# A change to a kernel

A Trainium2 kernel in raw Bass. Each change is traced through the code before it is run; then its result is given, and at the end why.

## The inputs

From the reference program:

~~~python
kernel_name = 'mk_metaformer_d4_conv_nchw512_r4_8f98a1'
~~~

The reference program's inputs, by name, type and shape:

~~~text
x: float32 [2, 128, 48, 48]
L0_conv_gn_w: float32 [128]
L0_conv_gn_b: float32 [128]
L0_conv_qkv_w: float32 [384, 128, 3, 3]
L0_conv_qkv_b: float32 [384]
L0_conv_scale: float32 [8]
L0_conv_out_w: float32 [128, 128, 3, 3]
L0_conv_out_b: float32 [128]
L0_ffn_gate_w: float32 [128, 8]
L0_ffn_w1: float32 [8, 128, 512]
L0_ffn_b1: float32 [8, 512]
L0_ffn_w2: float32 [8, 512, 128]
L0_ffn_b2: float32 [8, 128]
L0_ffn_ln_g: float32 [128]
L0_ffn_ln_b: float32 [128]
L1_conv_Wq: float32 [16, 128]
L1_conv_bq: float32 [16]
L1_conv_Wk: float32 [16, 128]
L1_conv_bk: float32 [16]
L1_conv_Wv: float32 [128, 128]
L1_conv_bv: float32 [128]
L1_ffn_Wr: float32 [128, 8]
L1_ffn_br: float32 [8]
L1_ffn_W1: float32 [8, 128, 512]
L1_ffn_b1: float32 [8, 512]
L1_ffn_W2: float32 [8, 512, 128]
L1_ffn_b2: float32 [8, 128]
L2_conv_conv_w: float32 [32, 128, 1, 1]
L2_conv_conv_b: float32 [32]
L2_conv_conv_k_w: float32 [1, 2, 1, 1]
L2_conv_conv_k_b: float32 [1]
L2_conv_conv_k2_w: float32 [1, 2, 1, 1]
L2_conv_conv_k2_b: float32 [1]
L2_conv_conv_kernel_w: float32 [25, 1, 1, 1]
L2_conv_conv_kernel_b: float32 [25]
L2_conv_conv_kernel2_w: float32 [9, 1, 1, 1]
L2_conv_conv_kernel2_b: float32 [9]
L2_conv_adap_bias: float32 [32]
L2_conv_atrous_bias: float32 [32]
L2_conv_fuse_w: float32 [128, 64, 1, 1]
L2_conv_fuse_b: float32 [128]
L2_ffn_weight: float32 [128, 128]
L2_ffn_bias: float32 [128]
L3_conv_dw_w: float32 [128, 1, 3, 3]
L3_conv_dw_b: float32 [128]
L3_conv_bn1_g: float32 [128]
L3_conv_bn1_b: float32 [128]
L3_conv_bn1_m: float32 [128]
L3_conv_bn1_v: float32 [128]
L3_conv_pw_w: float32 [128, 128, 1, 1]
L3_conv_pw_b: float32 [128]
L3_conv_bn2_g: float32 [128]
L3_conv_bn2_b: float32 [128]
L3_conv_bn2_m: float32 [128]
L3_conv_bn2_v: float32 [128]
L3_ffn_router_w: float32 [128, 8]
L3_ffn_w1: float32 [8, 128, 256]
L3_ffn_w2: float32 [8, 256, 128]
L3_ffn_w3: float32 [8, 128, 256]
~~~

## The kernel

This version passes the check below. Parts that the changes do not touch are left out, as marked.

~~~python
import concourse.bass as bass
from concourse import mybir
from concourse.alu_op_type import AluOpType as ALU
from contextlib import ExitStack
F32 = mybir.dt.float32
F32R = mybir.dt.float32r
BF16 = mybir.dt.bfloat16
I32 = mybir.dt.int32
ACT = mybir.ActivationFunctionType
AX = mybir.AxisListType
ds = bass.ds
B, C, H, W = 2, 128, 48, 48
ROWS = B * H
TR = 8
T = TR * W
NT = ROWS // TR
TB = H // TR
NTOK = ROWS * W
NC = NTOK // 128
CH = T // 128
PW = W + 2
PF = W + 4
NH, DH = 8, 16
E = 8
QY, QX = 3, 8
WY, WX = QY + 6, QX + 6
KEYS = WY * WX
NQ = QY * QX
SPI = H // QY
NBLK = W // QX
HG = NH // 2
# ... lines 32 to 35 left out
PARTS = 2
JUDGED = C + E
TILES = {top: (top * (NTOK // PARTS) + E * 127) // 128 for top in (1, 2)}
# ... lines 39 to 48 left out
class Params:
    def __init__(self, columns):
        self.at, n = {}, 0
        for name, width in columns:
            self.at[name] = (n, width)
            n += width
        self.width = n
    def __getitem__(self, name):
        return self.at[name]
PARAMS = Params([
# ... lines 59 to 61 left out
    ("gn_w", 1), ("gn_b", 1), ("qkv_b", 3), ("scale", NH), ("out_b", 1), ("ln_g", 1), ("ln_b", 1),
# ... lines 63 to 72 left out
class Stage:
    def __init__(self, nc, name):
        self.nc, self.name, self.sems, self.ctx = nc, name, [], ExitStack()
    def sb(self, name, shape, dt=F32):
        return self.ctx.enter_context(self.nc.sbuf_tensor(f"{self.name}_{name}", shape, dt))
    def ps(self, name, shape=(128, 512), dt=F32):
        return self.ctx.enter_context(self.nc.psum_tensor(f"{self.name}_{name}", list(shape), dt))
    def sem(self, name):
        s = self.nc.alloc_semaphore(f"{self.name}_{name}")
        self.sems.append(s)
        return s
# ... lines 84 to 90 left out
def rows48(ap):
    return ap.rearrange("p (r w) -> p r w", w=W)
# ... lines 93 to 96 left out
def tile(tensor, t):
    return tensor[:, ds(t * TR, TR), :]
def layer_norm(nc, P, name, X, eps, out, loads=()):
    HELD = 4
    with Stage(nc, name) as s:
# ... lines 102 to 108 left out
        rows_turned, copied, measured, step, root_in, root_out, scale_ready = map(
            s.sem, ("rows_turned", "copied", "measured", "step", "root_in", "root_out", "scale_ready"))
        normed_by_dve, normed_by_act, turned_back, stored = map(s.sem, ("normed_by_dve", "normed_by_act", "turned_back", "stored"))
        by_dve, by_act = range(CH - 1), range(CH - 1, CH)
        with nc.Block() as block:
            @block.sync
            def _(sp):
                for target, source, arrived in loads:
                    sp.dma_start(target, source).then_inc(arrived, 16)
            @block.tensor
            def _(pe):
                for t in range(NT):
# ... lines 121 to 125 left out
                for t in range(NT):
# ... lines 127 to 134 left out
            def _(act):
                act.preload_act_table(ACT.Sqrt)
                for t in range(NT):
# ... lines 138 to 143 left out
                for t in range(NT + LAG):
                    if t < NT:
# ... lines 146 to 152 left out
                    if k >= 0:
                        act.wait_ge(turned_back, k + 1)
                        act.activation(out[:, k * TR:(k + 1) * TR, :], rows48(back[k % HELD][:, 0:T]), ACT.Copy).then_inc(stored, 1)
            @block.vector
            def _(dve):
                link = Chain(dve, step)
                for t in range(NT):
# ... lines 160 to 174 left out
                for t in range(NT):
# ... lines 176 to 188 left out
def group_norm(nc, P, XN, high, low, full, weights, weights_high, weights_low, weights_loaded, tables, tables_rounded, tables_loaded, clears, cleared):
    with Stage(nc, "gn") as s:
# ... lines 191 to 197 left out
        step, moments_ready, grouped_ready, inv_ready, rstd_ready, affine_ready, weights_split, second_ready = map(
            s.sem, ("step", "moments_ready", "grouped_ready", "inv_ready", "rstd_ready", "affine_ready", "weights_split", "second_ready"))
        side_rounded = s.sem("side_rounded")
        def inside(image, b):
            return image[:, b * PW + 1:b * PW + 1 + H, 1:1 + W]
        with nc.Block() as block:
            @block.sync
            def _(sp):
                for target, source in clears:
                    sp.dma_start(target, source).then_inc(cleared, 16)
            @block.gpsimd
            def _(pool):
# ... lines 210 to 216 left out
                for rounded, given in zip(tables_rounded, tables):
                    last = pool.tensor_copy(rounded[0:1 + QY + QX, :, :], given[:, :, :])
                last.then_inc(side_rounded, 1)
                pool.wait_ge(side_rounded, 2)
                pool.tensor_scalar(tables_rounded[1][0:1, :, :], P("scale", rows=1).rearrange("p (h a) -> p h a", a=1)
                                   .broadcast_to([1, NH, NQ]), -1.0, None, ALU.mult)
# ... lines 223 to 225 left out
            def _(dve):
                link = Chain(dve, step)
                for b in range(B):
                    for t in range(TB):
                        last = dve.bn_stats(stats[:, b, t, :], XN[:, b * H + t * TR:b * H + (t + 1) * TR, :].rearrange("p r w -> p (r w)"))
# ... lines 231 to 258 left out
            def _(act):
                act.wait_ge(weights_loaded, 32)
                act.activation(weights_high, weights, ACT.Copy).then_inc(weights_split, 1)
                act.wait_ge(inv_ready, 1)
                act.activation(rstd[:, :], inv[:, :], ACT.Sqrt).then_inc(rstd_ready, 1)
                act.wait_ge(affine_ready, 1)
                act.activation(full[:, H:2 * H, :], XN[:, H:2 * H, :], ACT.Identity, bias=shift[:, 1:2], scale=gain[:, 1:2])
                act.activation(inside(high, 1), XN[:, H:2 * H, :], ACT.Identity, bias=shift[:, 1:2], scale=gain[:, 1:2]).then_inc(second_ready, 1)
def attention_layer(nc, P, high, low, wqkv_high, wqkv_low, wout, masks, query_side, V, Q, K, X):
    STRIPS = B * SPI
    UPS = NBLK // 2
    UNITS = STRIPS * UPS
    HELD = 3
    QS = 3
    with Stage(nc, "l0") as s:
        with ExitStack() as released:
            squares = [released.enter_context(nc.sbuf_tensor(f"l0_squares{m}", [128, TR, W], F32)) for m in range(2)]
            factor = [released.enter_context(nc.sbuf_tensor(f"l0_factor{m}", [128, TR, W], F32)) for m in range(2)]
        queries = [s.sb(f"queries{k}", [128, NH, 2, QY * W], F32R) for k in reversed(range(QS))][::-1]
        parts = [s.sb(f"parts{k}", [128, 2, QY * W], F32R) for k in range(2)]
        keys = [s.sb(f"keys{u}", [128, 2, 2, KEYS], F32R) for u in range(HELD)]
        values = [s.sb(f"values{u}", [128, 2, KEYS]) for u in range(HELD)]
        probs = [s.sb(f"probs{u}", [KEYS, 2, 2, HG * NQ]) for u in range(2)]
        columns = [s.sb(f"columns{u}", [KEYS, 2, 2, VA]) for u in range(2)]
        inv = [s.sb(f"inv{u}", [HG * NQ, 4]) for u in range(2)]
        own = [s.sb(f"own{u}", [HG * NQ, 4, HG]) for u in range(2)]
        normed = [s.sb(f"normed{u}", [HG * NQ, 2, C]) for u in range(2)]
        strip = [s.sb(f"strip{k}", [128, QY, W]) for k in range(2)]
        scores = [s.ps(f"scores{u}") for u in range(2)]
        turned_v = [s.ps(f"turned_v{u}") for u in range(2)]
        mixed = [s.ps(f"mixed{u}") for u in range(2)]
        turned_o = [s.ps(f"turned_o{u}") for u in range(2)]
        conv = [mixed[0], mixed[1], turned_o[0]]
        lengths = [turned_o[1], turned_v[1]]
        wout_high, wout_low = wqkv_high[:, :, 0:C], wqkv_low[:, :, 0:C]
        conv_ready, conv_used, skipped, step = map(s.sem, ("conv_ready", "conv_used", "skipped", "step"))
        squared, summed, inv_ready, factor_ready, scaled = (
            [s.sem(f"{n}{m}") for m in range(2)] for n in ("squared", "summed", "inv_ready", "factor_ready", "scaled"))
        prepared, weights_rounded, weights_split = map(s.sem, ("prepared", "weights_rounded", "weights_split"))
        zeroed = [s.sem(f"zeroed{k}") for k in range(QS)]
        queries_loaded = [s.sem(f"queries_loaded{k}") for k in range(QS)]
        parts_rounded, parts_split, keys_rounded, keys_split, values_staged = map(
            s.sem, ("parts_rounded", "parts_split", "keys_rounded", "keys_split", "values_staged"))
        scored, exped, v_turned, v_ready, mixed_ready, sums_inverted, own_ready, normed_ready, o_turned, o_stored, strip_rounded, strip_split = map(
            s.sem, ("scored", "exped", "v_turned", "v_ready", "mixed_ready", "sums_inverted", "own_ready", "normed_ready",
                    "o_turned", "o_stored", "strip_rounded", "strip_split"))
        out_ready, out_used = map(s.sem, ("out_ready", "out_used"))
        images = (Q, K, V)
        taps = lambda w_high, w_low: [(tap, w, x) for tap in range(9) for w, x in ((w_high, high), (w_high, low), (w_low, high))]
        into, out_of = taps(wqkv_high, wqkv_low), taps(wout_high, wout_low)
        HALF = 14
        def rows_of(t):
            return slice(t * TR, (t + 1) * TR)
        def corner(n):
            k = n // UPS
            return min(max(k % SPI * QY - 3, 0), H - WY) + k // SPI * H
        def last_tile(n):
            return (corner(n) + WY - 1) // TR
        def windows(image, n):
            at = n % UPS * 2
            first, second = (min(max(bx * QX - 3, 0), W - WX) for bx in (at, at + 1))
# ... lines 320 to 322 left out
            return buffer.rearrange("p g (y x) -> p g y x", x=WX)
        def strip_of(image, k):
            return image[:, k * QY:(k + 1) * QY, :].rearrange("p y x -> p (y x)")
        def variant(n, g):
            k, bx = n // UPS % SPI, n % UPS * 2 + g
            return ((k > 0) + (k == SPI - 1)) * 3 + (bx > 0) + (bx == NBLK - 1)
        def padded_rows(image, k):
            row = k // SPI * PW + k % SPI * QY + 1
            return image[:, row:row + QY, 1:1 + W]
        with nc.Block() as block:
            @block.sync
            def _(sp):
                for k in range(STRIPS):
                    if k < QS:
                        sp.wait_ge(zeroed[k], 1)
                    else:
                        sp.wait_ge(scored, (k - QS + 1) * UPS)
                    sp.wait_ge(parts_split, k + 1)
                    for h in range(NH):
                        part = slice(h * DH, (h + 1) * DH)
                        sp.dma_start(queries[k % QS][part, h, :, :].bitcast(F32), parts[k % 2][part, :, :].bitcast(F32)).then_inc(queries_loaded[k % QS], 16)
            @block.gpsimd
            def _(pool):
                def add_skip(t):
                    pool.tensor_tensor(X[:, rows_of(t), :], X[:, rows_of(t), :], V[:, rows_of(t), :], ALU.add).then_inc(skipped, 1)
                def split_queries(k):
                    pool.wait_ge(parts_rounded, k + 1)
                    pool.tensor_tensor(parts[k % 2][:, 1, :], strip_of(Q, k), parts[k % 2][:, 0, :], ALU.subtract).then_inc(parts_split, 1)
                def stage(n):
                    u = n % HELD
                    pool.wait_ge(keys_rounded, n + 1)
                    pool.tensor_tensor(held(keys[u][:, 1, :, :]), windows(K, n), held(keys[u][:, 0, :, :]), ALU.subtract).then_inc(keys_split, 1)
                    if n >= HELD:
                        pool.wait_ge(v_turned, n - HELD + 1)
                    pool.wait_ge(conv_used, last_tile(n) * 3 + 3)
                    pool.tensor_copy(held(values[u][:, :, :]), windows(V, n)).then_inc(values_staged, 1)
                def split_strip(k):
                    pool.wait_ge(strip_rounded, k + 1)
                    pool.tensor_tensor(padded_rows(low, k), strip[k % 2][:, :, :], padded_rows(high, k), ALU.subtract).then_inc(strip_split, 1)
                for t in range(NT):
                    add_skip(t)
                pool.memset(queries[1][:, :, :, :].bitcast(F32), 0.0).then_inc(zeroed[1], 1)
                for u in range(2):
# ... lines 366 to 373 stand in the diff
                for n in range(HELD, UNITS):
                    stage(n)
                    k = n // UPS
                    if n % UPS == 0 and k <= 9:
                        pool.wait_ge(weights_rounded, 1)
                        pool.tensor_tensor(wout_low[:, k - 1, :], wout[:, k - 1, :], wout_high[:, k - 1, :], ALU.subtract).then_inc(weights_split, 1)
                    if n % UPS == 1 and k + 1 < STRIPS:
                        split_queries(k + 1)
                    if n % UPS == 1 and k >= 2:
                        split_strip(k - 2)
# ... lines 384 to 386 left out
            def _(pe):
                def convolve(t, c, first, last):
                    b, i = t // TB, t % TB
                    for k in range(first, last):
                        tap, w, x = into[k]
                        row = b * PW + i * TR + tap // 3
                        done = pe.matmul(rows48(conv[c][:, 0:T]), w[:, tap, c * C:(c + 1) * C], x[:, row:row + TR, tap % 3:tap % 3 + W],
                                         start=k == 0, stop=k == len(into) - 1)
                    return done
                def sum_heads(m, t):
                    pe.wait_ge(squared[m], t + 1)
                    if t > 0:
                        pe.wait_ge(inv_ready[m], t)
                    pe.matmul(lengths[m][:, 0:T], P("same_head"), squares[m][:, :, :].rearrange("p r w -> p (r w)"), start=True, stop=True).then_inc(summed[m], 1)
                def score(n):
                    u, k = n % 2, n // UPS
                    if n % UPS == 0:
                        pe.wait_ge(queries_loaded[k % QS], (k // QS + 1) * 16 * NH)
                    pe.wait_ge(keys_split, n + 1)
                    if n >= 2:
                        pe.wait_ge(exped, n - 1)
                    for g in range(2):
                        at = n % UPS * 2 + g
                        target = scores[u][0:KEYS, g * NH * NQ:(g + 1) * NH * NQ]
                        def of(l):
                            return queries[k % QS][:, :, l, :].rearrange("p h (y x) -> p h y x", x=W)[:, :, :, at * QX:(at + 1) * QX]
                        pe.matmul(target, masks[:, variant(n, g), :], query_side[:, :, :].rearrange("f h q -> f (h q)"), start=True, stop=False)
                        for i, (lk, lq) in enumerate(((0, 0), (0, 1), (1, 0))):
                            last = pe.matmul(target, keys[n % HELD][:, lk, g, :], of(lq), start=False, stop=i == 2)
                    last.then_inc(scored, 1)
                def turn_values(n):
                    u = n % 2
                    pe.wait_ge(values_staged, n + 1)
                    if n >= 2:
                        pe.wait_ge(v_ready, n - 1)
                    elif n == 1:
                        pe.wait_ge(inv_ready[1], NT)
                    for g in range(2):
                        last = pe.transpose(turned_v[u][0:KEYS, g * C:(g + 1) * C], values[n % HELD][:, g, :], P("identity"))
                    last.then_inc(v_turned, 1)
                def weigh(n):
# ... lines 428 to 432 left out
                    else:
                        pe.wait_ge(conv_used, NT * 3)
# ... lines 435 to 439 left out
                def turn(n):
# ... lines 441 to 444 left out
                    for g in range(2):
                        target = turned_o[u][:, 0:2 * HG * NQ].rearrange("c (r g x) -> c r g x", g=2, x=QX)[:, :, g, :]
                        last = pe.transpose(target, normed[u][:, g, :], P("identity", rows=HG * NQ, width=HG * NQ))
                    last.then_inc(o_turned, 1)
                def convolve_out(t):
                    b, i = t // TB, t % TB
                    pe.wait_ge(strip_split, b * SPI + min(i * TR + TR, H - 1) // QY + 1)
                    if t >= 2:
                        pe.wait_ge(out_used, t - 1)
                    for k, (tap, w, x) in enumerate(out_of):
                        row = b * PW + i * TR + tap // 3
                        last = pe.matmul(rows48(scores[t % 2][:, 0:T]), w[:, tap, :], x[:, row:row + TR, tap % 3:tap % 3 + W],
                                         start=k == 0, stop=k == len(out_of) - 1)
                    last.then_inc(out_ready, 1)
                for t in range(NT):
# ... lines 460 to 476 left out
                for t in range(NT):
                    convolve_out(t)
            @block.scalar
            def _(act):
                act.preload_act_table(ACT.Sqrt)
                def evacuate(t, c):
                    act.wait_ge(conv_ready, t * 3 + c + 1)
                    act.activation(images[c][:, rows_of(t), :], rows48(conv[c][:, 0:T]), ACT.Identity, bias=P("qkv_b", first=c, width=1)).then_inc(conv_used, 1)
                def root(m, t):
                    act.wait_ge(inv_ready[m], t + 1)
                    act.activation(squares[m][:, :, :], factor[m][:, :, :], ACT.Sqrt, scale=P("channel_scale")).then_inc(factor_ready[m], 1)
                def round_queries(k):
                    act.wait_ge(scaled[0], (k * QY + QY - 1) // TR + 1)
                    if k >= 2:
                        act.wait_ge(queries_loaded[(k - 2) % QS], ((k - 2) // QS + 1) * 16 * NH)
                    act.activation(parts[k % 2][:, 0, :], strip_of(Q, k), ACT.Copy).then_inc(parts_rounded, 1)
                def round_strip(k):
                    act.wait_ge(o_stored, (k + 1) * UPS)
                    act.activation(padded_rows(high, k), strip[k % 2][:, :, :], ACT.Copy).then_inc(strip_rounded, 1)
                for t in range(NT):
                    evacuate(t, 0)
                    if t == NT - 2:
                        for k in range(2):
                            round_queries(k)
                    evacuate(t, 1)
                    root(0, t)
                    act.wait_ge(skipped, t + 1)
# ... lines 504 to 507 left out
                for n in range(UNITS):
                    u, k = n % 2, n // UPS
                    act.wait_ge(scored, n + 1)
                    if n >= 2:
                        act.wait_ge(mixed_ready, n - 1)
                    act.activation(probs[u][:, :, :, :].rearrange("k g p q -> k (g p q)"), scores[u][0:KEYS, 0:2 * NH * NQ], ACT.Exp).then_inc(exped, 1)
# ... lines 514 to 518 left out
                    if n % UPS == 0 and k + 2 < STRIPS:
                        round_queries(k + 2)
                    if n % UPS == 2 and k >= 1:
# ... lines 522 to 524 left out
            def _(dve):
                link = Chain(dve, step)
                def square(m, t):
                    dve.wait_ge(conv_used, t * 3 + m + 1)
                    dve.tensor_tensor(squares[m][:, :, :], images[m][:, rows_of(t), :], images[m][:, rows_of(t), :], ALU.mult).then_inc(squared[m], 1)
                def invert(m, t):
                    dve.wait_ge(summed[m], t + 1)
                    link(dve.tensor_scalar(factor[m][:, :, :], rows48(lengths[m][:, 0:T]), 1e-6, None, ALU.add))
                    dve.reciprocal(factor[m][:, :, :], factor[m][:, :, :]).then_inc(inv_ready[m], 1)
                def scale(m, t):
                    dve.wait_ge(factor_ready[m], t + 1)
                    dve.tensor_tensor(images[m][:, rows_of(t), :], images[m][:, rows_of(t), :], squares[m][:, :, :], ALU.mult).then_inc(scaled[m], 1)
                def round_keys(n):
                    dve.wait_ge(scaled[1], last_tile(n) + 1)
                    if n >= HELD:
                        dve.wait_ge(scored, n - HELD + 1)
# ... lines 541 to 555 left out
                def gather(n):
                    u, k = n % 2, n // UPS
                    dve.wait_ge(o_turned, n + 1)
                    if n % UPS == 0 and k >= 2:
                        dve.wait_ge(strip_split, k - 1)
                    at = n % UPS * 2 * QX
                    dve.tensor_reduce(strip[k % 2][:, :, at:at + 2 * QX],
                                      turned_o[u][:, 0:2 * HG * NQ].rearrange("c (h y x) -> c y x h", h=HG, y=QY), AX.X, ALU.add).then_inc(o_stored, 1)
                for t in range(NT):
# ... lines 565 to 568 left out
                    if t == NT - 3:
                        dve.memset(queries[0][:, :, :, :].bitcast(F32), 0.0).then_inc(zeroed[0], 1)
                    if t == NT - 2:
# ... lines 572 to 582 left out
                for t in range(NT):
# ... lines 584 to 597 left out
def mixture(nc, P, name, X, room, eps, judge, bias, top, renormalise, w_in, w_out, b2, act_func, weights_loaded, loads, slots, slots_cleared, results,
            earlier, ones, second=None, gated_unit=False):
    G = GROUP
    NP = NC // PARTS
    TP = NP // CH
# ... lines 603 to 607 left out
    SENT = 1.3 * NP * top
    COST = 1.45 if gated_unit else 1.95
    norm_at = [26.0 * b for b in range(PARTS)]
    sent_at = [24.0 + SENT * b for b in range(PARTS)]
    expert_at = [26.0 + SENT + max(SENT, tiles * COST) * b for b in range(PARTS)]
    weights_at = [max(norm_at[b] + 22, min(norm_at[-1] + 25, expert_at[0] - 7)) + b * 0.5 for b in range(PARTS)]
    fetched_at = [at + tiles * COST + 6.0 for at in expert_at]
    FETCH = [(tiles - 4) * COST] * (PARTS - 1) + [SENT]
    MOVES = NP * top
    with Stage(nc, name) as s:
        both = range(PARTS)
# ... lines 619 to 650 left out
        rows_turned, rows_copied, x_turned_ready, xg_ready, own_ready, pre_ready, gate_ready, h_ready, out_ready, y_ready, back_turned, added = map(
            s.sem, ("rows_turned", "rows_copied", "x_turned_ready", "xg_ready", "own_ready", "pre_ready", "gate_ready", "h_ready",
                    "out_ready", "y_ready", "back_turned", "added"))
        measured, root_in, root_out, scale_ready, tokens_ready, kept_ready, picked, ranked, slots_ready, codes_ready, exp_in, exp_out, landed, mixing, step = (
            [s.sem(f"{n}{b}") for b in both] for n in (
                "measured", "root_in", "root_out", "scale_ready", "tokens_ready", "kept_ready", "picked", "ranked", "slots_ready",
                "codes_ready", "exp_in", "exp_out", "landed", "mixing", "step"))
        folded, biased, w_scaled, table_loaded = map(s.sem, ("folded", "biased", "w_scaled", "table_loaded"))
        x_loaded = [s.sem(f"x_loaded{u}") for u in range(XIN)]
        stored = [s.sem(f"stored{u}") for u in range(2)]
        fetched = [[s.sem(f"fetched{b}{i}") for i in range(TP)] for b in both]
# ... lines 662 to 682 left out
        with nc.Block() as block:
            @block.tensor
            def _(pe):
                def part(b):
                    for t in range(TP):
                        yield norm_at[b] + t
                        n = b * TP + t
# ... lines 690 to 696 left out
                    yield norm_at[b] + 18
                    pe.wait_ge(rows_copied, (b + 1) * TP)
# ... lines 699 to 705 left out
                    for r in range(-2, tiles + 2):
                        yield expert_at[b] + r * COST
# ... lines 708 to 724 left out
                        if 0 <= r - 2 < tiles:
                            if r == 2:
                                pe.wait_ge(codes_ready[b], 1)
                            load(r - 2)
                            pe.wait_ge(h_ready, n - 2 + 1)
                            if n >= 4:
                                pe.wait_ge(y_ready, n - 4 + 1)
                            e = expert(r - 2)
                            for c in range(HC):
                                last = pe.matmul(out[n % 2][:, 0:C], h[(n - 2) % HELD][:, c * 128:(c + 1) * 128],
                                                 w_out[:, ds(e * (HC * C) + c * C, C)], start=c == 0, stop=c == HC - 1)
                            last.then_inc(out_ready, 1)
                    for i in range(TP):
                        yield fetched_at[b] + (i + 1) * FETCH[b] / TP + 4
                        n = b * TP + i
                        if i == 0:
                            pe.wait_ge(slots_ready[PARTS - 1], top)
                        if n >= 2:
                            pe.wait_ge(added, n - 1)
                        if top == 2:
                            pe.wait_ge(mixing[b], 2 * i + 2)
                        else:
                            pe.wait_ge(fetched[b][i], 16 * CH)
                        for j in range(CH):
                            last = pe.transpose(turned[n % 2][:, j * C:(j + 1) * C], tokens[b][:, i * CH + j, :], P("identity"))
                        last.then_inc(back_turned, 1)
                def fold():
                    yield expert_at[0] - 12
# ... lines 753 to 758 left out
                weave(*[part(b) for b in both], *([fold()] if second else []))
            @block.scalar
            def _(act):
                def part(b):
                    if b == 0:
                        act.preload_act_table(ACT.Sqrt)
                    for t in range(TP):
                        yield norm_at[b] + t + 0.5
                        n = b * TP + t
                        act.wait_ge(rows_turned, n + 1)
                        act.activation(rows[b][:, t * CH:(t + 1) * CH, :].rearrange("p n c -> p (n c)"), turned[n % 2][:, 0:CH * JUDGED], ACT.Copy).then_inc(rows_copied, 1)
                    yield norm_at[b] + 8
# ... lines 771 to 773 left out
                    for j in range(NP):
                        yield norm_at[b] + 11 + 0.3 * j
# ... lines 776 to 781 left out
                    if second:
                        yield norm_at[b] + 17
                        act.wait_ge(tokens_ready[b], TP)
# ... lines 785 to 788 left out
                    if top == 2:
                        yield weights_at[b]
# ... lines 791 to 794 left out
                    if b == 0:
                        yield expert_at[0] - 5
                        act.preload_act_table(act_func)
                    for r in range(-2, tiles + 3):
                        yield expert_at[b] + r * COST + 0.1
# ... lines 800 to 824 left out
                def fold():
                    yield expert_at[0] - 9
# ... lines 827 to 829 left out
                weave(*[part(b) for b in both], *([fold()] if second else []))
            @block.vector
            def _(dve):
                def part(b):
                    link = Chain(dve, step[b])
                    dve.memset(counted[b][:, NP, :], 0.0)
                    for t in range(TP):
                        yield norm_at[b] + t + 1
                        dve.wait_ge(rows_copied, b * TP + t + 1)
# ... lines 839 to 841 left out
                    yield norm_at[b] + 7
# ... lines 843 to 865 left out
                    yield norm_at[b] + 11
# ... lines 867 to 887 left out
                    yield norm_at[b] + 19
# ... lines 889 to 900 left out
                    yield norm_at[b] + 24
# ... lines 902 to 912 left out
                    if top == 2:
                        yield weights_at[b] + 3
# ... lines 915 to 923 left out
                    for r in range(-2, tiles + 2):
                        yield expert_at[b] + r * COST + 0.2
# ... lines 926 to 952 left out
                    for i in range(TP + 1):
                        yield fetched_at[b] + (i + 1) * FETCH[b] / TP + 3
                        if i < TP and top == 2:
# ... lines 956 to 969 left out
                        if i >= 1:
                            n = b * TP + i - 1
                            dve.wait_ge(back_turned, n + 1)
                            dve.tensor_tensor(tile(X, n), tile(X, n), rows48(turned[n % 2][:, 0:T]), ALU.add).then_inc(added, 1)
                def fold():
                    yield expert_at[0] - 5
# ... lines 976 to 978 left out
                weave(*[part(b) for b in both], *([fold()] if second else []))
            @block.gpsimd
            def _(pool):
                def part(b):
                    yield sent_at[b]
# ... lines 984 to 995 left out
                    yield fetched_at[b]
# ... lines 997 to 1000 left out
                    for n in range(NP):
                        for k in range(top):
                            if b < PARTS - 1:
# ... lines 1004 to 1006 left out
                weave(*[part(b) for b in both])
            @block.sync
            def _(sp):
                def fetch(b):
                    for i in range(groups):
                        yield expert_at[b] + max((i - 2) * G, i * 0.1 - 2) * COST
                        g = b * groups + i
                        if i == 0:
                            sp.wait_ge(landed[b], 16 * NP * top)
                        if g >= XIN:
                            sp.wait_ge(x_turned_ready, until(g - XIN))
                        sp.dma_start(x_in[g % XIN][:, :, :], of_group(slots[b], i)).then_inc(x_loaded[g % XIN], 16)
                def store(b):
                    for i in range(groups):
                        yield expert_at[b] + (i + 1) * G * COST + 5
                        g = b * groups + i
                        sp.wait_ge(y_ready, until(g))
                        sp.dma_start(of_group(results[b], i), y[g % 2][:, :, :]).then_inc(stored[g % 2], 16)
                for target, source, arrived in loads:
                    sp.dma_start(target, source).then_inc(arrived, 16)
                weave(*[program(b) for b in both for program in (fetch, store)])
def attention(nc, P, XN, X):
    KEYS = H * W
# ... lines 1030 to 1039 left out
    with Stage(nc, "at") as s:
# ... lines 1041 to 1043 left out
        with ExitStack() as first:
            proj = [first.enter_context(nc.psum_tensor(f"at_proj{m}", [128, 512], F32)) for m in range(2)]
            values = [first.enter_context(nc.psum_tensor(f"at_values{u}", [128, 512], F32)) for u in range(2)]
            projected, copied, proj_used, valued, values_used = map(s.sem, ("projected", "copied", "proj_used", "valued", "values_used"))
            with nc.Block() as block:
                @block.tensor
                def _(pe):
                    for t in range(NT):
                        for m, weights in enumerate(("wq", "wk")):
                            if t:
                                pe.wait_ge(proj_used, 2 * t - 1 + m)
                            pe.matmul(rows48(proj[m][0:128, 0:T]), P(weights), XN[:, t * TR:(t + 1) * TR, :], start=True, stop=True).then_inc(projected, 1)
# ... lines 1056 to 1061 left out
                def _(act):
                    for t in range(NT):
# ... lines 1064 to 1070 left out
                def _(dve):
                    dve.memset(v[:, :, C:VC], 1.0)
                    for t in range(NT):
# ... lines 1074 to 1092 left out
        q_staged, sampled_ready, sampled_used, peaks_ready, peaks_turned, peaks_staged, scored, exped, mixed_ready, normed_ready, mix_turned, added, step = map(
            s.sem, ("q_staged", "sampled_ready", "sampled_used", "peaks_ready", "peaks_turned", "peaks_staged", "scored", "exped",
                    "mixed_ready", "normed_ready", "mix_turned", "added", "step"))
        peak_step, inv_ready = s.sem("peak_step"), s.sem("inv_ready")
# ... lines 1097 to 1103 left out
        with nc.Block() as block:
            @block.gpsimd
            def _(pool):
                pool.tensor_copy(staged[0][:, :], q[:, 0:T]).then_inc(q_staged, 1)
                def stage(g, u, b, after):
                    if after is not None:
                        pool.wait_ge(scored, g * KC + SCORES)
# ... lines 1111 to 1113 left out
            def _(pe):
# ... lines 1115 to 1142 left out
                def body(g, u, b, after):
                    pe.wait_ge(peaks_staged, g + 1)
                    for n in range(KC):
                        pe.wait_ge(exped, g * KC + n + 1)
                        pe.matmul(scores[n % SCORES][:, 0:T], k[:, (b * KC + n) * 128:(b * KC + n + 1) * 128], staged[u][:, :],
                                  start=True, stop=True).then_inc(scored, 1)
# ... lines 1149 to 1158 left out
                pe.sem_inc(scored, SCORES)
# ... lines 1160 to 1166 left out
            def _(act):
                act.preload_act_table(ACT.Exp)
                act.sem_inc(exped, SCORES)
                def body(g, u, b, after):
                    for n in range(KC):
                        act.wait_ge(scored, g * KC + n + 1 + SCORES)
# ... lines 1173 to 1230 left out
def dynamic_conv(nc, P, XN, X):
    TAPS = 10
    CM = 32
    with Stage(nc, "dc") as s:
# ... lines 1235 to 1246 left out
        kernels_ready, part_ready, f_rounded, f_split, rounded, split = map(
            s.sem, ("kernels_ready", "part_ready", "f_rounded", "f_split", "rounded", "split"))
        zeroed, step, mean_ready, g_pre, g_ready, bias_pre, pre_ready, act_taken, dve_taken, filters_ready, conv_ready, conv_used = map(
            s.sem, ("zeroed", "step", "mean_ready", "g_pre", "g_ready", "bias_pre", "pre_ready", "act_taken", "dve_taken",
                    "filters_ready", "conv_ready", "conv_used"))
        def copy_of_f(t, j):
            b, i = t // TB, t % TB
            row = b * PF + i * TR + 2
            first = 1 if j == 3 else 0
            return F[j * CM:(j + 1) * CM, row:row + TR, first + 2 - j:2 - j + W], first
        with nc.Block() as block:
            @block.gpsimd
            def _(pool):
                pool.memset(F[:, :, :], 0.0).then_inc(zeroed, 1)
# ... lines 1261 to 1265 left out
            def _(pe):
                for t in range(NT):
# ... lines 1268 to 1270 left out
                    pe.matmul(rows48(pre[t % 2][:, 0:T]), P("conv_w"), XN[:, t * TR:(t + 1) * TR, :], start=True, stop=True).then_inc(pre_ready, 1)
# ... lines 1272 to 1275 left out
                for b in range(B):
                    pe.wait_ge(f_split, b + 1)
                    pe.wait_ge(split, b + 1)
                    with pe.Fori(0, TB // 2) as i:
                        for u in range(2):
# ... lines 1281 to 1284 left out
                            for k, (tap, w, x) in enumerate(products):
                                last = pe.matmul(rows48(conv[u][:, 0:T]), w[:, b, tap, :],
                                                 x[:, ds(i * (2 * TR) + (b * PF + u * TR + tap % 5), TR), 4 * (tap // 5):4 * (tap // 5) + W],
# ... lines 1288 to 1290 left out
            def _(act):
                act.preload_act_table(ACT.Relu)
                act.wait_ge(zeroed, 1)
                for t in range(NT):
                    act.wait_ge(pre_ready, t + 1)
                    for j in range(2):
                        target, first = copy_of_f(t, j)
                        last = act.activation(target, rows48(pre[t % 2][j * CM:(j + 1) * CM, 0:T])[:, :, first:W], ACT.Relu,
# ... lines 1299 to 1302 left out
                act.wait_ge(dve_taken, NT)
                act.wait_ge(act_taken, NT)
# ... lines 1305 to 1313 left out
            def _(dve):
# ... lines 1315 to 1318 left out
                dve.tensor_scalar(mean[:, :], sums[:, :], 1.0 / (H * W), None, ALU.mult).then_inc(mean_ready, 1)
                dve.wait_ge(zeroed, 1)
                for t in range(NT):
                    dve.wait_ge(pre_ready, t + 1)
                    for j in range(2, 4):
                        target, first = copy_of_f(t, j)
                        last = dve.tensor_scalar(target, rows48(pre[t % 2][j * CM:(j + 1) * CM, 0:T])[:, :, first:W],
# ... lines 1326 to 1349 left out
                with dve.Fori(0, NT // 2) as i:
# ... lines 1351 to 1354 left out
def quantised(nc, P, U, X):
    with Stage(nc, "qf") as s:
        sums, totals = s.sb("sums", [128, 2]), s.sb("totals", [128, 2])
        shifted, sign, weight = (s.sb(n, [128, C]) for n in ("shifted", "sign", "weight"))
        y = [s.sb(f"y{u}", [128, TR, W]) for u in range(2)]
        level = [s.sb(f"level{u}", [128, TR, W]) for u in range(2)]
        sums_ps = s.ps("sums_ps")
        product = [s.ps(f"product{u}") for u in range(2)]
        step, sums_ready, totals_ready, shifted_ready, sign_ready, weight_ready, product_ready, y_ready, y_used, rounding = map(
            s.sem, ("step", "sums_ready", "totals_ready", "shifted_ready", "sign_ready", "weight_ready", "product_ready", "y_ready", "y_used", "rounding"))
        with nc.Block() as block:
            @block.tensor
            def _(pe):
# ... lines 1368 to 1370 left out
                with pe.Fori(0, NT // 2) as i:
# ... lines 1372 to 1376 left out
            def _(act):
# ... lines 1378 to 1381 left out
                with act.Fori(0, NT // 2) as i:
# ... lines 1383 to 1388 left out
            def _(dve):
# ... lines 1390 to 1401 left out
                with dve.Fori(0, NT // 2) as i:
# ... lines 1403 to 1423 left out
def pruned(nc, P, XN, X):
    with Stage(nc, "pr") as s:
        XP = s.sb("xp", [128, B * PW, PW])
        acc = s.sb("acc", [128, H, W])
        H1 = s.sb("h1", [128, ROWS, W])
# ... lines 1429 to 1433 left out
        zeroed, step, padded, inv_ready, root_ready, affine, diagonal_ready, conv_ready, conv_used, acc_ready, h1_ready = map(
            s.sem, ("zeroed", "step", "padded", "inv_ready", "root_ready", "affine", "diagonal_ready", "conv_ready", "conv_used", "acc_ready", "h1_ready"))
        weight_ready, mixed_ready = map(s.sem, ("weight_ready", "mixed_ready"))
        image = lambda tensor, b: tensor[:, b * H:(b + 1) * H, :]
        with nc.Block() as block:
            @block.gpsimd
            def _(pool):
                pool.memset(XP[:, :, :], 0.0).then_inc(zeroed, 1)
            @block.tensor
            def _(pe):
                pe.wait_ge(diagonal_ready, 1)
                pe.wait_ge(padded, 2)
                with pe.Fori(0, TB // 2) as i:
                    for u in range(2):
                        pe.wait_ge(conv_used, i * 2 + (u + 1))
                        for tap in range(9):
                            last = pe.matmul(rows48(conv[u][:, 0:T]), diagonal[:, tap, :],
                                             XP[:, ds(i * (2 * TR) + (PW + u * TR + tap // 3), TR), tap % 3:tap % 3 + W], start=tap == 0, stop=tap == 8)
# ... lines 1452 to 1459 left out
            def _(act):
                act.preload_act_table(ACT.Sqrt)
                act.sem_inc(conv_used, FREE)
                act.wait_ge(zeroed, 1)
                for b in range(B):
                    act.activation(XP[:, b * PW + 1:b * PW + 1 + H, 1:1 + W], image(XN, b), ACT.Copy).then_inc(padded, 1)
# ... lines 1466 to 1474 left out
                with act.Fori(0, NT // 2) as i:
# ... lines 1476 to 1479 left out
            def _(dve):
# ... lines 1481 to 1495 left out
                link(dve.tensor_scalar(acc[:, :, :], XP[:, 0:H, 0:W], P("dw_w", width=1), None, ALU.mult))
                for tap in range(1, 9):
                    done = dve.scalar_tensor_tensor(acc[:, :, :], XP[:, tap // 3:tap // 3 + H, tap % 3:tap % 3 + W], P("dw_w", first=tap, width=1),
# ... lines 1499 to 1515 left out
def build(nc, x, params, masks, query_side, wqkv_in, wout_in, w1_0, w2_0, b2_0, w1_1, w2_1, b2_1, w13_3, w2_3, out):
    IN, OUT, BESIDE = E * (512 + 4), E * 512, E * C
    slots, results = ([nc.dram_tensor(f"{n}{b}", (SLOTS[2] * 128, C), F32, kind="Internal").ap() for b in range(PARTS)] for n in ("slots", "results"))
    with ExitStack() as ctx:
        sb = lambda name, shape, dt=F32: ctx.enter_context(nc.sbuf_tensor(name, shape, dt))
        X = sb("X", [128, ROWS, W])
        U = sb("U", [128, ROWS, W])
# ... lines 1523 to 1529 left out
        def P(name, rows=128, first=0, width=None):
            at, w = PARAMS[name]
            return params_sb[0:rows, at + first:at + first + (width or w - first)]
        def images(tensor):
            return tensor[:, :, :].rearrange("p (b r) w -> p b (r w)", b=B)
        with Stage(nc, "given") as s:
            parts = s.sb("parts", [128, 4, E])
            sums = s.ps("sums")
            params_loaded, parts_ready, summed = map(s.sem, ("params_loaded", "parts_ready", "summed"))
            with nc.Block() as block:
                @block.sync
                def _(sp):
                    sp.dma_start(params_sb[:, :], params).then_inc(params_loaded, 16)
                    sp.dma_start(images(X), x.rearrange("b c h w -> c b (h w)")).then_inc(loaded, 16)
                    sp.wait_ge(loaded, 16)
                @block.tensor
                def _(pe):
                    pe.wait_ge(parts_ready, 1)
                    pe.matmul(sums[:, 0:4 * E], P("ones"), parts[:, :, :].rearrange("p k e -> p (k e)"), start=True, stop=True).then_inc(summed, 1)
                @block.vector
                def _(dve):
                    dve.memset(zeros[:, :], 0.0)
                    dve.wait_ge(params_loaded, 16)
                    dve.tensor_copy(parts[:, 1, :], P("gate_1"))
                    dve.tensor_copy(parts[:, 2, :], P("gate_3"))
                    dve.tensor_scalar(parts[:, 0, :], P("gate_0"), P("ln_g"), None, ALU.mult)
                    dve.tensor_scalar(parts[:, 3, :], P("gate_0"), P("ln_b"), None, ALU.mult).then_inc(parts_ready, 1)
# ... lines 1557 to 1563 left out
                    for k, layer in enumerate((0, 1, 3)):
                        dve.scalar_tensor_tensor(judge[layer][:, C:JUDGED], sums[:, k * E:(k + 1) * E], -1.0 / C, parts[:, k, :], ALU.mult, ALU.add)
        with ExitStack() as layer:
            lsb = lambda name, shape, dt=F32, side="left": layer.enter_context(nc.sbuf_tensor(name, shape, dt, side=side))
# ... lines 1568 to 1570 left out
            query_side_sb = lsb("query_side_sb", [128, NH, NQ], F32R)
            high, low, wqkv_high, wqkv_low = (lsb(name, shape, F32R) for name, shape in (
                ("high", [128, B * PW, PW]), ("low", [128, B * PW, PW]), ("wqkv_high", [128, 9, 3 * C]), ("wqkv_low", [128, 9, 3 * C])))
            with ExitStack() as given:
                wqkv, masks_in, side_in, full = (given.enter_context(nc.sbuf_tensor(name, shape, F32, side="right")) for name, shape in (
                    ("wqkv", [128, 27 * C]), ("masks_in", [1 + QY + QX, 9, KEYS]), ("side_in", [1 + QY + QX, NH, NQ]), ("full", [128, ROWS, W])))
                layer_norm(nc, P, "ln0", X, 1e-6, U, loads=[(wqkv[:, :], wqkv_in, conv_loaded), (flat(wout), wout_in, conv_loaded),
                                                            (masks_in[:, :, :], masks, masks_loaded), (side_in[:, :, :], query_side, masks_loaded)])
                group_norm(nc, P, U, high, low, full, wqkv[:, :], flat(wqkv_high), flat(wqkv_low), conv_loaded,
                           (masks_in, side_in), (masks_sb, query_side_sb), masks_loaded,
                           [(slots[b].rearrange("(a p) c -> p a c", p=128), zeros[:, :].rearrange("p (a c) -> p a c", a=1).broadcast_to([128, SLOTS[2], C]))
                            for b in range(PARTS)], slots_cleared)
            Q, K = (lsb(n, [128, ROWS, W], F32, side="right") for n in ("Q", "K"))
            attention_layer(nc, P, high, low, wqkv_high, wqkv_low, wout, masks_sb, query_side_sb, U, Q, K, X)
        in_a, out_a, beside_a = sb("in_a", [128, IN]), sb("out_a", [128, OUT]), sb("beside_a", [128, BESIDE])
        with ExitStack() as until_3:
            in_b, out_b, beside_b = (until_3.enter_context(nc.sbuf_tensor(n, [128, width], F32)) for n, width in (
                ("in_b", IN), ("out_b", OUT), ("beside_b", BESIDE)))
            mixture(nc, P, "m1", X, U, 1e-5, judge[0], router_bias[:, :], 2, False, in_a[:, :], out_a, beside_a, ACT.Gelu, (loaded_0, 48),
                    [(in_a[:, :], w1_0, loaded_0), (out_a[:, :], w2_0, loaded_0), (beside_a[:, :], b2_0, loaded_0),
                     (in_b[:, :], w1_1, loaded_1), (out_b[:, :], w2_1, loaded_1), (beside_b[:, :], b2_1, loaded_1)],
                    slots, (slots_cleared, 16 * PARTS), results, earlier, ones, second=1e-5)
            layer_norm(nc, P, "ln2", X, 1e-6, U)
            attention(nc, P, U, X)
            mixture(nc, P, "m3", X, U, 1e-5, judge[1], P("br"), 1, False, in_b[:, :], out_b, beside_b, ACT.Gelu, (loaded_1, 48),
                    [(in_a[:, 0:OUT], w13_3, loaded_3), (out_a[:, 0:OUT // 2], w2_3, loaded_3)],
                    slots, (slots_cleared, 16 * PARTS), results, earlier, ones)
# ... lines 1598 to 1603 left out
        mixture(nc, P, "m7", X, U, 1e-5, judge[3], None, 2, True, in_a[:, 0:OUT], out_a, None, ACT.Silu, (loaded_3, 32), [],
                slots, (slots_cleared, 16 * PARTS), results, earlier, ones, gated_unit=True)
        with Stage(nc, "store") as s:
            stored = s.sem("stored")
            with nc.Block() as block:
                @block.sync
                def _(sp):
                    sp.dma_start(out.rearrange("b c h w -> c b (h w)"), images(X)).then_inc(stored, 16)
                    sp.wait_ge(stored, 16)
def _pack(given):
# ... lines 1614 to 1625 left out
    def below(a, *at):
        out = np.zeros((128, np.asarray(a).reshape(np.shape(a)[0], -1).shape[1]), f)
        for row in at:
# ... lines 1629 to 1676 left out
    for n in (1, 2):
        for part in "gbmv":
            values[f"bn{n}_{part}"] = column(g[f"L3_conv_bn{n}_{part}"])
    packed = np.zeros((128, PARAMS.width), f)
    for name, (at, width) in PARAMS.at.items():
        packed[:, at:at + width] = np.asarray(values[name])
    return packed
def _window_masks():
# ... lines 1685 to 1694 left out
    rows, columns = outside(H, QY, WY), outside(W, QX, WX)
    keys = np.zeros((1 + QY + QX, 3, 3, WY, WX), np.float32)
    keys[0] = 1
    keys[1:1 + QY] = rows.transpose(1, 0, 2)[:, :, None, :, None]
    keys[1 + QY:] = columns.transpose(1, 0, 2)[:, None, :, None, :]
    queries = np.zeros((1 + QY + QX, NH, QY, QX), np.float32)
    for y in range(QY):
        queries[1 + y, :, y, :] = 1
    for x in range(QX):
        queries[1 + QY + x, :, :, x] = 1
    return (keys.reshape(1 + QY + QX, 9, KEYS), queries.reshape(1 + QY + QX, NH, NQ))
# ... lines 1706 to 1738 left out
~~~

## The check

Each version is built for the chip and then run in the instruction-level simulator with its race detector on. The run must end, and the outputs must be finite and agree with the reference within bounds. A version can fail by a data race, a semaphore race, a deadlock, NaN or inf, wrong values, a read of memory that it has not written, or a refusal by the build. The simulator fills memory that was never written with NaN and refuses most reads of bytes that still belong to an earlier tile. The race detector takes semaphore waits and drains, with what follows from them, as order. Queue order serves between TensorE's matmuls and transposes, except in the row-tile case below; on another engine it does not order a compute instruction's write after an earlier compute instruction's read, whatever the distance. It also counts as data races, when nothing orders them, two engines on one PSUM bank and 32-partition quadrant, reads included; two matmuls from different row tiles of one tiling mode into one bank and quadrant; and two Pool instructions in which different Q7 cores both read or both write the same 16 partitions, the cores being counted from each operand's start partition. A wait on an engine's compute instruction covers its earlier compute instructions. Most reads of SBUF or PSUM bytes last written under another tensor's name are refused, padding included.

## Change 1, to the kernel above

~~~diff
--- before.py
+++ after.py
@@ -366,8 +366,6 @@
                     pool.memset(columns[u][:, :, :, :], 1.0).then_inc(prepared, 1)
                 for k in range(2):
                     split_queries(k)
-                for m in range(2):
-                    pool.wait_ge(scaled[m], NT)
                 pool.memset(queries[QS - 1][:, :, :, :].bitcast(F32), 0.0).then_inc(zeroed[QS - 1], 1)
                 for n in range(HELD):
                     stage(n)
~~~

### Trace

1. The diff has one hunk, in the gpsimd block of `attention_layer`. It removes `for m in range(2): pool.wait_ge(scaled[m], NT)`, which stood between `split_queries(k)` for k = 0, 1 and `pool.memset(queries[QS - 1]...)`. With QS = 3 the buffer is `queries[2]`. The semaphores touched are `scaled[0]` and `scaled[1]`, with NT = 96 // 8 = 12. No shape, PSUM bank or increment changes.

2. Semaphore counts. `scale(m, t)` still increments `scaled[m]` once per tile. The waits `scaled[0]` in `round_queries` and `scaled[1]` in `round_keys` remain. Removing a wait takes no increment away, so no deadlock comes from it. `zeroed[2]` is still incremented once and `sp.wait_ge(zeroed[k], 1)` still meets it.

3. What shares bytes with `queries[2]`? `squares[0..1]` and `factor[0..1]` are entered on the `released` stack, each `[128, TR, W]` F32 = 8 * 48 * 4 = 1536 bytes per partition, 6144 in all. The stack closes before `queries = [... for k in reversed(range(QS))][::-1]`. That order allocates k = 2 first, with 8 * 2 * 144 * 4 = 9216 bytes. It starts where `squares[0]` started, so it covers all four released buffers. `queries[1]` begins 9216 bytes up and `queries[0]` after it, clear of the 6144. That fits their memsets standing without such a wait.

4. Who uses the released buffers, and until when? `square(m, t)` on Vector writes `squares[m]`; `sum_heads` on TensorE reads it; `invert` writes `factor[m]`; `root` on Scalar reads `factor[m]` and writes `squares[m]`; `scale` reads `squares[m]`. The last trip is t = 11, and its `scale` brings `scaled[m]` to 12. The removed waits named exactly that point.

5. Does something else hold the memset until then? Pool's earlier work is twelve `add_skip`, the memset of `queries[1]`, the `columns` memsets and `split_queries(0)`, `split_queries(1)`. The strongest wait among these is `pool.wait_ge(parts_rounded, 2)`. `parts_rounded` comes from `round_queries`, which Scalar runs for k = 0, 1 inside `if t == NT - 2`, that is t = 10, after `evacuate(10, 0)`. Its own waits are `scaled[0] >= (0 + 2) // 8 + 1 = 1` and `(3 + 2) // 8 + 1 = 1`. So the wait covers Scalar's queue only up to the middle of t = 10.

6. What stands after that on Scalar? `evacuate(10, 1)` and `root(0, 10)` follow, then the t = 11 trip with `evacuate(11, 0)` and `root(0, 11)`. `square(0, 11)` waits for `conv_used >= 34`, which is reached only by `evacuate(11, 0)`, later in Scalar's order than both `round_queries`. Hence the Vector write of `squares[0]` for t = 11, its TensorE read, the `factor[0]` write, the Scalar rewrite and the `scale` read all come after the event Pool waits for. `root(0, 10)` is after it too.

7. Could the order run the other way, memset before those accesses? The memset increments `zeroed[2]`, whose only printed waiter is Sync at k = 2, and Sync feeds `queries_loaded[2]`, which gates scoring. `square`, `sum_heads`, `invert`, `root` and `scale` wait on `conv_used`, `squared`, `summed`, `inv_ready` and `factor_ready`, none of which Pool increments. Scalar's `skipped` waits cover `add_skip`, issued before the memset. The left-out Vector loop lines do not alter the Scalar and TensorE pair shown here.

8. Timing. Two tiles of convolution, 2 * 81 matmuls of 384 columns, are still largely ahead when `parts_rounded` reaches 2. Pool needs two short subtractions and then zeroes 2304 elements per partition. The memset therefore falls among the t = 10 and t = 11 accesses. The Trainium skill's architecture page says engines run in parallel and order only through semaphores, so nothing hides the overlap.

9. Other consequences. Zeros could replace squares or roots, giving wrong norms, and a read of `squares` last written as `queries2` would be refused by name. Both depend on which access lands first. The missing order between Pool's write and the Vector, TensorE and Scalar accesses holds on every schedule.

10. Forecast: the unordered memset over `squares` and `factor` is met first, as a data race in SBUF. The refused read by tensor name is the nearest alternative.

Verdict before the run: it fails with a data race (chance of passing: 3 in 100).

### Result

The version failed with a data race.

~~~text
RaceCondition: Single-core race (core 0)
WRITE(l0_queries2) without proper synchronization with prior op READ(l0_squares1) which is DVE instruction #191, but this WRITE is only synchronized with DVE instructions through #190.
Prior Instruction I-6299 : DVE TensorTensor wait:S[l0_factor_ready1]>=10 out=[dt.float32@K_set+3456:[[4608, 128], [1, 384]]] in=[dt.float32@K_set+3456:[[4608, 128], [1, 384]], dt.float32@l0_squares1_set:[[384, 128], [1, 384]]] op=AluOpType.mult  update:S[l0_scaled1]++1
Current Instruction I-891 :  PL Memset out=[dt.float32@l0_queries2_set:[[2304, 128], [1, 2304]]] mode=Const constant=0  update:S[l0_zeroed2]++1
~~~

## Trying a fix

Steps 3 to 6 found this. The message's WRITE is Pool's memset of `l0_queries2`; its READ is DVE #191, `scale(1, t)` of `l0_squares1`, with Pool ordered through #190. Both `scaled[m]` totals must precede that memset, but need not precede the first three `stage` calls.

~~~diff
--- before.py
+++ after.py
@@ -367,7 +367,9 @@
                 for k in range(2):
                     split_queries(k)
-                pool.memset(queries[QS - 1][:, :, :, :].bitcast(F32), 0.0).then_inc(zeroed[QS - 1], 1)
                 for n in range(HELD):
                     stage(n)
+                for m in range(2):
+                    pool.wait_ge(scaled[m], NT)
+                pool.memset(queries[QS - 1][:, :, :, :].bitcast(F32), 0.0).then_inc(zeroed[QS - 1], 1)
                 for n in range(HELD, UNITS):
                     stage(n)
~~~

Both waits at 12 cover the last uses of the released buffers, while the first three stages stay free of them. Those stages keep their own waits on `keys_rounded` and `conv_used`. Sync needs `zeroed[2]` only at k = 2, after the strips that stages 0 to 2 do not depend on, so no cycle appears. The remaining risk is an order in left-out lines that had leaned on the earlier waits. Chance of passing: 92 in 100.

The patched version passed the check.

The pass bears out that the memset needed order after the released buffers' uses. The patch cures the race; it was not run on a chip. It restores both removed waits, three stages later, so the early memset is given up. Both totals must precede the memset, but one wait, for `scaled[1]` at 12, would order both if the left-out Vector loop runs `scale(0, 11)` before `scale(1, 11)`. No run tested that.

## Why change 1 failed

The stated check takes semaphore waits, with what follows from them, as order between engines. Before the change, the two waits at `NT` put the last `scale` of each `m` ahead of the memset, and with it the chain that feeds that `scale`.

A chip would be exposed too: the Trainium skill's architecture page calls unsynchronised access to the same memory by parallel engines a real hazard. Zeros could replace factors still to be read.

The trace in hindsight. The forecast was right, by the real cause. Steps 3, 5 and 6 decided it.

Step 8 is incomplete where it names only "the t = 10 and t = 11 accesses": the reported read waits for `l0_factor_ready1` at 10, which makes it `scale(1, 9)`, so on Vector the uncovered set begins at t = 9. The message gives missing order, not times, so it neither confirms nor refutes where the memset falls in time. Step 8's timing was a guess, resting partly on left-out TensorE lines, and the race needs none of it.

The result settles step 9's doubt: the race is reported first, not a read refused by name. The patched version passes with the wait and the memset placed after the first three `stage` calls, so those calls did not need the removed order to pass the check.

To carry over. When a wait is removed before a write to a buffer that reuses released storage, list every last reader and writer of the old tensors on each engine and check that a remaining wait covers it. Here a gate through Scalar at t = 10 did not cover Vector's read at t = 9.
